# A change to a kernel

A Trainium2 kernel in raw Bass. Each change is traced through the code before it is run; then its result is given, and at the end why.

## The inputs

The reference program's inputs, by name, type and shape:

~~~text
x: float32 [625, 512]
src: int32 [10000]
dst: int32 [10000]
edge_attr_64: float32 [10000, 64]
edge_weight: float32 [10000]
node_vec1: float32 [625, 1]
L0_gnn_W_e: float32 [8, 512, 64]
L0_gnn_W_r: float32 [8, 512, 64]
L0_gnn_a: float32 [8, 320]
L0_ffn_w_gate: float32 [1408, 512]
L0_ffn_w_up: float32 [1408, 512]
L0_ffn_w_down: float32 [512, 1408]
L1_gnn_Wm: float32 [512, 256]
L1_gnn_bm: float32 [256]
L1_gnn_W1: float32 [512, 128]
L1_gnn_b1: float32 [128]
L1_gnn_gamma: float32 [128]
L1_gnn_beta: float32 [128]
L1_gnn_W2: float32 [128, 512]
L1_gnn_b2: float32 [512]
L1_ffn_gate_w: float32 [512, 8]
L1_ffn_W1: float32 [8, 512, 64]
L1_ffn_W2: float32 [8, 64, 512]
L1_ffn_W3: float32 [8, 512, 64]
L2_gnn_Ws: float32 [3, 576, 512]
L2_gnn_bs: float32 [3, 512]
L2_gnn_gammas: float32 [3, 512]
L2_gnn_betas: float32 [3, 512]
L2_ffn_Wg: float32 [512, 8]
L2_ffn_W1: float32 [8, 512, 64]
L2_ffn_b1: float32 [8, 64]
L2_ffn_W2: float32 [8, 64, 512]
L2_ffn_b2: float32 [8, 512]
L3_gnn_f_w1: float32 [64, 16]
L3_gnn_f_b1: float32 [16]
L3_gnn_f_w2: float32 [16, 16]
L3_gnn_f_b2: float32 [16]
L3_gnn_s1_w: float32 [4, 16, 512]
L3_gnn_s1_b: float32 [4, 512]
L3_gnn_b1_w: float32 [4, 16, 512]
L3_gnn_b1_b: float32 [4, 512]
L3_gnn_wq: float32 [4, 512, 512]
L3_gnn_bq: float32 [4, 512]
L3_gnn_wk: float32 [4, 512, 512]
L3_gnn_bk: float32 [4, 512]
L3_gnn_wv: float32 [4, 512, 512]
L3_gnn_bv: float32 [4, 512]
L3_gnn_wo: float32 [4, 512, 512]
L3_gnn_bo: float32 [4, 512]
L3_gnn_s2_w: float32 [4, 16, 512]
L3_gnn_s2_b: float32 [4, 512]
L3_gnn_b2_w: float32 [4, 16, 512]
L3_gnn_b2_b: float32 [4, 512]
L3_gnn_m_w1: float32 [4, 512, 512]
L3_gnn_m_b1: float32 [4, 512]
L3_gnn_m_w2: float32 [4, 512, 512]
L3_gnn_m_b2: float32 [4, 512]
L3_ffn_gate_w: float32 [8, 512]
L3_ffn_biases: float32 [8]
L3_ffn_w1: float32 [8, 512, 1024]
L3_ffn_w3: float32 [8, 512, 1024]
L3_ffn_w2: float32 [8, 1024, 512]
L3_ffn_sw1: float32 [512, 1024]
L3_ffn_sw3: float32 [512, 1024]
L3_ffn_sw2: float32 [1024, 512]
~~~

## The kernel

This version passes the check below. Parts that the changes do not touch are left out, as marked.

~~~python
from contextlib import ExitStack, contextmanager
import numpy as np
import concourse.bass as bass
from concourse import mybir
F32, F32R, BF16, I16, I32, U32 = (mybir.dt.float32, mybir.dt.float32r, mybir.dt.bfloat16,
                                  mybir.dt.int16, mybir.dt.int32, mybir.dt.uint32)
ALU, ACT, AX = mybir.AluOpType, mybir.ActivationFunctionType, mybir.AxisListType
N, E, D = 625, 10000, 512
P, NT = 125, 5
ET = E // P
GROUPS = ET // 4
CHUNKS = GROUPS // 2
PAIR_ROWS = 128 * 3053
K4 = D // 128
HEADS0, DH0 = 8, 64
HEADS3 = 4
BLOCKS = 4
# ... lines 18 to 22 left out
STEPS = 10
MARKS = ET // STEPS
# ... lines 25 to 32 left out
SHARED_1 = NT + 2 * SLOTS_X
LAST_UNIT = SHARED_1 + NT
# ... lines 35 to 40 stand in the diff
R_END = 4736
class Tally:
    def __init__(self, engine):
        self.engine, self.count, self.turn, self.per, self.base = engine, {}, None, {}, {}
    def add(self, sem, n=1):
        self.count[sem.name] = self.count.get(sem.name, 0) + n
        return self.now(sem)
    def now(self, sem):
        c = self.count.get(sem.name, 0)
        if self.turn is None:
            return c
        return self.turn * self.per.get(sem.name, 0) + c
# ... lines 53 to 55 left out
        self.turn, self.per, before = turn, per, dict(self.count)
# ... lines 57 to 115 left out
def bcast(row, at, n, parts):
    return row[bass.ds(at, n)].partition_broadcast(parts)
class Slot:
    def __init__(self, ap, filled, taken):
        self.ap, self.filled, self.taken = ap, filled, taken
class Slots:
    def __init__(self, slots, tally):
        self.slots, self.tally, self.turn = slots, tally, {"T": 0, "W": 0, "N": 0}
# ... lines 124 to 127 left out
        before = None if first else self.tally.now(s.filled)
        return s, self.tally.add(s.filled), before
    def skip(self, **kinds):
        for kind, n in kinds.items():
            for _ in range(n):
                self.next(kind)
    def align(self):
        self.turn = {"T": 0, "W": 0, "N": 0}
def program(nc, a, out, loops):
    ctx = ExitStack()
    def sb(name, shape, dt=F32):
        return ctx.enter_context(nc.sbuf_tensor(name, shape, dt))
# ... lines 140 to 142 left out
    def sem(name):
        return ctx.enter_context(nc.semaphore(name))
# ... lines 145 to 149 left out
    with ctx:
        X = sb("X", [128, NT, D])
        Y = sb("Y", [128, NT, D])
        HRT_LOW = passing("HRT_LOW", [128, 4, N + 1], F32R)
        XT = sb("XT", [128, K4 * N + 4])[:, 0:K4 * N].rearrange("p (c n) -> p c n", c=K4)
        with nc.sbuf_tensor("WR_left", [128, 2 * K4 * D], F32):
            LEFT = passing("LEFT", [128, 2, 2, 4, P], F32R)
        WR = sb("WR", [128, 2, 3, K4 * D])
# ... lines 158 to 170 left out
        MODW = sb("MODW", [128, 4, D])
        BR = sb("BR", [128, 3, D])
        CS = sb("CS", [128, C_END])
        PC = sb("PC", [128, 3 * K4 * BLOCKS])
        FW = sb("FW", [64, 16 + 128 + 1])
        FB2 = sb("FB2", [128, 1])
# ... lines 177 to 191 left out
        IDST_ROWS = sb("IDST", [128, ET], U32)
        IDST = IDST_ROWS[0:P, :]
        SIDX = sb("SIDX", [128, ET], U32)
        FS_ROWS = sb("FS", [128, 9 * ET])
        FS = FS_ROWS[0:P, :].rearrange("p (r e) -> p r e", r=9)
# ... lines 197 to 199 left out
        U = sb("U", [P, NT, HEADS0])
        UP = sb("UP", [P, NT, HEADS0, 2])
        SH = sb("SH", [P, 2, HEADS0, 2])
        SLOPES = sb("SLOPES", [P, 2])
# ... lines 204 to 212 stand in the diff
        UVT = sb("UVT", [128, 3, 4 * HEADS0])
        HT_, XL_, PT_, KT_, V_, PR_ = 0, 2500, 5060, 8185, 10745, 13305
# ... lines 215 to 217 left out
        with nc.sbuf_tensor("AR_parts", [128, HR_], F32):
            HR = passing("HR", [128, NT, HEADS0, 2, DH0], F32R)
# ... lines 220 to 224 left out
        def view(at, parts, *shape, dt=F32):
            n = 1
            for s in shape:
                n *= s
            words = n if dt in (F32, I32, U32) else (n + 1) // 2
            v = AR[0:parts, at:at + words]
            if dt != F32:
                v = v.bitcast(dt)[:, 0:n]
            if len(shape) == 1:
                return v
            names = "abc"[:len(shape)]
            return v.rearrange(f"p ({' '.join(names)}) -> p {' '.join(names)}",
                               **{k: s for k, s in zip(names[1:], shape[1:])})
# ... lines 238 to 242 left out
        V = view(V_, P, NT, D)
        PRB = view(PR_, P, NT, N)
        ROWS = view(PR_, P, R_END)
        HOT = [HOT0, HOT1]
        IDB = [view(12696 + 2000 * b, 128, 2, 1000, dt=I32) for b in range(2)]
        APART = [view(16696 + 250 * b, P, 4 * P, dt=BF16) for b in range(4)]
        SAME = [view(500 * b, P, MARKS, P, dt=BF16) for b in range(2)]
        THIRD = WR[:, 0, 2, :]
        SRC_ROWS, DST_ROWS = (THIRD[0:ET, P * i:P * (i + 1)].bitcast(I32) for i in range(2))
        WEIGHT_ROWS, KEYT, EXP_ROWS = (THIRD[0:ET, P * i:P * (i + 1)] for i in range(2, 5))
        V3 = THIRD[:, 640:1024].rearrange("p (c n) -> p c n", c=K4)
# ... lines 254 to 259 stand in the diff
              for b in range(4)]
        ZB = YF[0:P, 2276:2532].bitcast(BF16)
        FIRST = WR[:, 0, 0, :]
# ... lines 263 to 268 left out
        SUMS_IN = [MODW[0:P, 1:4, :].rearrange("p a b -> p (a b)")[:, 0:2 * N].rearrange(
            "p (q c) -> p q c", c=2), BR[0:P, :, :].rearrange("p a b -> p (a b)")[:, 0:2 * N].rearrange(
            "p (q c) -> p q c", c=2)]
        TWICE = BR[0:1, 1:3, :].rearrange("p a b -> p (a b)")
# ... lines 273 to 295 left out
        SP0 = [view(HT_ + 625 * b, P, N) for b in range(4)]
        PTS = [view(HR_ + 2 * NT * D + 5000 + 625 * b, P, NT, P) for b in range(2)]
        SG = [view(PT_ + 625 * b, 128, N) for b in range(2)]
        ROW = [view(PT_ + 1250 + 512 * b, P, D) for b in range(2)]
        MF = view(KT_, P, NT, 256)
        HB = view(V_, P, NT, 128)
        HBT = view(V_ + 640, 128, N)
        GE = [[view(PT_ + 1250 + 512 * (2 * b + i), P, D) for i in range(2)] for b in range(2)]
        EMB = view(PT_, 64, N)
        EMN = view(PT_ + 625, 64, N)
        EMR = view(PT_ + 1250, 64, N)
# ... lines 307 to 313 stand in the diff
        SCL = [[WR[:, 0, 1, 1024 + D * b:1024 + D * (b + 1)] for b in range(2)]] + 2 * [
            [BR[:, 1 + b, :] for b in range(2)]]
        ID = CS[:, C_ID:C_ID + 128]
        SEL = CS[0:8, C_SEL:C_SEL + D]
        def wm(s, j, n=D):
            return WR[:, s, j, :].rearrange("p (c n) -> p c n", c=K4)[:, :, 0:n]
        PS = ctx.enter_context(nc.psum_tensor("PS", [128, 8 * BANK], F32))
        slots = {}
        for kind, at, size in (("T", 0, BANK), ("W", 2 * BANK, 2 * BANK), ("N", 6 * BANK, BANK)):
            slots[kind] = [Slot(PS[:, at + k * size:at + (k + 1) * size], sem(f"filled_{kind}{k}"),
# ... lines 324 to 327 left out
        x_in, consts_in, index_in, arow_in, small_in = map(sem, (
            "x_in", "consts_in", "index_in", "arow_in", "small_in"))
        loaded = [sem("weights_in_0"), sem("weights_in_1")]
# ... lines 331 to 333 left out
        vector_step = sem("vector_step")
        start_done = sem("pool_constants")
# ... lines 336 to 341 stand in the diff
        weighed_ready = sem("weighed_ready")
        scattered = sem("scores_scattered")
        sums_scattered = [sem(f"sums_scattered_{b}") for b in range(2)]
        clear_row_ready, sums_cleared = sem("clear_row_ready"), sem("sums_cleared")
        scores_cleared = sem("scores_cleared")
        keys_ready, totals_ready = sem("keys_ready"), sem("totals_ready")
# ... lines 348 to 391 left out
        def loads(sp):
            n = Tally("sp")
            sp.dma_start(CS[:, :], a["consts"]).then_inc(consts_in, 16)
            for lo, hi in zip(WIDE_ROWS, WIDE_ROWS[1:]):
                sp.dma_start(X[lo:hi, :, :], a["x"].rearrange("(t p) d -> p t d", p=P)[lo:hi])\
                  .then_inc(x_in, 16)
            batch = [0]
            def load(mats):
# ... lines 400 to 403 left out
                for dst, src in mats:
                    sp.dma_start(dst, src).then_inc(loaded[k % 2], 16)
                    landed[k % 2] += 16
            def mat(s, j, name, at=None):
# ... lines 408 to 413 stand in the diff
                    sp.dma_start(IDB[j % 2][:, r, :], bcast(ids, 1000 * j, 1000, 128))\
                      .then_inc(ids_in[j % 2], 16)
# ... lines 416 to 420 left out
            for b in range(2):
                sp.dma_start(pair_sums[b].rearrange("(p q) c -> p (q c)", p=128)
                             .rearrange("p (a q) -> p a q", a=2),
                             FLAT[1].unsqueeze(1).broadcast_to([128, 2, 3053])).then_inc(sums_cleared, 16)
            edge_ids(0)
            edge_ids(1)
# ... lines 427 to 432 stand in the diff
            for g in range(4):
                edge_rows(g)
# ... lines 435 to 468 left out
            sp.dma_start(ROWS, bcast(a["rows"], 0, R_END, P)).then_inc(rows_in, 16)
# ... lines 470 to 482 left out
            def mlp_rows(i):
# ... lines 484 to 486 left out
                sp.dma_start(BR[0:P, 2, :], bcast(a["brow"], i * 3 * D + 2 * D, D, P)).then_inc(br2_in, 16)
            sp.dma_start(EMN, bcast(a["noise"], 0, N, 64)).then_inc(noise_in, 16)
            sp.wait_ge(mod_split, 1)
            for q in range(4):
                sp.dma_start(x_slots[512 * q:512 * (q + 1), :].rearrange("(p s) d -> p s d", p=128),
                             MODW[:, :, :]).then_inc(slots_zeroed, 16)
            sp.dma_start(x_slots[2048:2048 + 128, :], MODW[:, 0, :]).then_inc(slots_zeroed, 16)
            sp.wait_ge(slots_zeroed, 16 * 5)
            k0 = batch[0]
            with sp.Fori(0, BLOCKS) as i:
# ... lines 497 to 499 left out
                for j in range(3):
                    sp.dma_start(WR[:, 1, j, :], a["qkv"][bass.ds(i * 3 + j, 1)].rearrange(
                        "a p n -> (a p) n")).then_inc(loaded[1], 16)
# ... lines 503 to 505 left out
                for j in range(3):
                    sp.dma_start(WR[:, 0, j, :], a["omm"][bass.ds(i * 3 + j, 1)].rearrange(
                        "a p n -> (a p) n")).then_inc(loaded[0], 16)
# ... lines 509 to 549 left out
        def _(sp):
            loads(sp)
            for t in range(NT):
                sp.wait_ge(out_ready, t + 1)
                sp.dma_start(out[P * t:P * (t + 1), :], X[0:P, t, :]).then_inc(out_done, 16)
            sp.wait_ge(out_done, 16 * NT)
        @block.tensor
        def _(pe):
            n = Tally("pe")
            psum = Slots(slots, n)
            mm = nc.tensor.matmul
            def fill(kind):
                s, _, before = psum.next(kind)
                if before is not None:
                    pe.wait_ge(s.taken, before)
                return s
            def weights(s, mats):
                pe.wait_ge(loaded[s], n.add(loaded[s], 16 * mats))
            def weights_done():
                pe.drain().then_inc(weights_used, 1)
            def wide(s, parts, terms, lhs, rhs):
                for c0, c1 in ((0, MAIN), (MAIN, N)):
                    for k in range(terms):
                        last = mm(s.ap[0:parts, c0:c1], lhs(k), rhs(k)[:, c0:c1],
                                  start=(k == 0), stop=(k == terms - 1))
                last.then_inc(s.filled, 1)
# ... lines 576 to 579 left out
            def tile(t):
                return slice(P * t, P * (t + 1))
# ... lines 582 to 591 left out
            def transpose_y():
                turn_y(y_ready)
            def all_taken(kinds):
                for kind in kinds:
                    for s in slots[kind]:
                        pe.wait_ge(s.taken, n.now(s.filled))
# ... lines 598 to 609 left out
            def project_narrow(w, t, cols=D, extra=()):
                s = fill("N")
                narrow(s, cols, list(extra) + [(XT[:, k, tile(t)], w[:, k, 0:cols]) for k in range(K4)])
            pe.wait_ge(consts_in, 16)
            pe.wait_ge(start_done, 9)
            s = fill("N")
            pe.wait_ge(layer_ready, n.add(layer_ready))
            nc.tensor.transpose(s.ap[0:1, 0:ET], SM[0:ET, 0:1], ID[0:ET, 0:ET]).then_inc(s.filled, 1)
            s = fill("N")
            pe.wait_ge(layer_ready, n.add(layer_ready))
            mm(s.ap[0:ET, 0:1], ONES[0:1, 0:ET], SM[0:1, 1:2], start=True, stop=True).then_inc(s.filled, 1)
# ... lines 621 to 638 stand in the diff
                s = fill("W")
                for keys, taken in marked:
                    pe.wait_ge(keys.taken, taken)
                for k in range(MARKS):
                    last = mm(s.ap[0:P, 4 * k:4 * k + 4], SAME[i % 2][:, k, :], CWP[:, MARKS * i + k, :],
                              start=True, stop=True)
                last.then_inc(s.filled, 1)
            for i in range(STEPS):
                marked = [keys_of_tiles(2 * i), keys_of_tiles(2 * i + 1)]
                if i:
                    totals(i - 1, before)
                before = marked
# ... lines 651 to 670 stand in the diff
            def zero(banks):
                for at, size in banks:
                    mm(PS[0:128, at:at + size], ZB[:, 0:128], ZB[:, 0:size], start=True,
                       stop=False, skip_group_check=True)
            def close(banks):
                for at, size in banks:
                    last = mm(PS[0:128, at:at + size], ZB[:, 0:128], ZB[:, 0:size], start=False,
# ... lines 678 to 721 left out
            def quantized(u):
                for k, (j, c, width) in enumerate(groups_of(u)):
                    g = fill("T")
                    pe.wait_ge(absw_ready, n.add(absw_ready))
                    mm(g.ap[:, 0:width], ONES[:, :], AW[u][k % 2][:, 0:width], start=True, stop=True)\
                        .then_inc(g.filled, 1)
                    yield
# ... lines 729 to 735 stand in the diff
                s = fill("T")
                for h in range(4):
                    last = mm(s.ap[:, P * h:P * (h + 1)], SPREAD[:, 4 * q + h, :],
                              HRT[4 * q + h][:, tile(t)].bitcast(F32), start=True, stop=True)
                last.then_inc(s.filled, 1)
                left_at.append((s, n.now(s.filled)))
            def raw(k):
                u, h = divmod(k, 4)
# ... lines 744 to 851 left out
            for t in range(NT):
                s = fill("T")
                pe.wait_ge(layer_ready, n.add(layer_ready))
                nc.tensor.transpose(s.ap[:, 0:P], HB[:, t, :], ID[0:P, 0:P]).then_inc(s.filled, 1)
# ... lines 856 to 861 left out
            pe.wait_ge(small_in, 16 * SMALLS)
# ... lines 863 to 902 left out
            pe.wait_ge(s.taken, n.now(s.filled))
# ... lines 904 to 1012 left out
            def down(k):
# ... lines 1014 to 1016 left out
                n, rows = sum_of(k), rows_of(k)
# ... lines 1018 to 1066 left out
        def _(act):
            n = Tally("act")
            psum = Slots(slots, n)
            fn = nc.scalar.activation
            def take(kind):
                s, k, _ = psum.next(kind)
                act.wait_ge(s.filled, k)
                return s
            def tile(t):
                return slice(P * t, P * (t + 1))
# ... lines 1077 to 1098 stand in the diff
                    fn(XT[:, :, tile(t)], s.ap[:, 0:4 * P].rearrange("p (c n) -> p c n", c=K4), ACT.Copy)\
                        .then_inc(s.taken, 1)
# ... lines 1101 to 1107 left out
            for t in range(NT):
                s = take("N")
                fn(HR[0:P, t, :, 0, :], s.ap[0:P, :].rearrange("p (h d) -> p h d", d=DH0), ACT.Copy)
                fn(Y[0:P, t, :], s.ap[0:P, :], ACT.Copy).then_inc(s.taken, 1)
# ... lines 1112 to 1123 stand in the diff
                    act.wait_ge(ids_in[g // 2 % 2], 32 * (g // 4 + 1))
                if q >= 4:
# ... lines 1126 to 1141 left out
            act.wait_ge(weights_used, 1)
            apart(0)
# ... lines 1144 to 1149 stand in the diff
                        apart(q + 1)
                    from_hot(q)
                    if k == 0:
# ... lines 1153 to 1155 left out
                        fn(S1[g % PARTS][:, :, 0:64], ER[g % 4], ACT.Copy).then_inc(high_ready, 1)
                    if k == 2:
                        act.wait_ge(edge_read, g + 1)
                        fn(S1[g % PARTS][:, :, 64:128], ERR[b], ACT.Copy).then_inc(middle_ready, 1)
                    if k == 4:
                        act.wait_ge(last_ready, g + 1)
                        fn(S2[g % PARTS][:, :, 0:64], ERR[b], ACT.Copy).then_inc(low_ready, 1)
# ... lines 1163 to 1177 left out
            fn(EA2[0:65, :], PS[0:65, 4 * BANK:4 * BANK + N], ACT.Copy).then_inc(graph_taken, 1)
            done = [0]
            def quantized(u, late=False):
# ... lines 1181 to 1188 left out
                act.wait_ge(loaded[(u + 1) % 2], n.now(loaded[(u + 1) % 2]) + 48)
# ... lines 1190 to 1215 left out
            def bent(k):
# ... lines 1217 to 1220 left out
                fn(BENT[k % 4], SP0[k % 4], ACT.Relu, bias=U[:, t, h:h + 1]).then_inc(bent_ready, 1)
# ... lines 1222 to 1227 left out
            def turned_head(k):
                act.wait_ge(heads_turned, k + 1)
                fn(PTS[k % 2], TURNED[:, :, 0:P], ACT.Copy).then_inc(heads_taken, 1)
            HEADS_ALL = NT * HEADS0
            left(0)
            left(1)
            for k in range(4):
# ... lines 1235 to 1241 stand in the diff
                if k + 3 < HEADS_ALL:
                    exp_scores(k + 3)
# ... lines 1244 to 1254 left out
            for s in slots["N"]:
                act.wait_ge(s.filled, n.now(s.filled))
            psum.align()
            def ffn_unit(chunks=K4, scaled=False, between=lambda: None):
# ... lines 1259 to 1267 left out
                if scaled:
                    for t in range(NT):
                        s = take("T")
                        fn(CT8[:, tile(t)], s.ap[0:8, 0:P], ACT.Copy).then_inc(s.taken, 1)
# ... lines 1272 to 1285 left out
            for f in range(4):
                s = take("W")
                fn(HT[:, f, :], s.ap[:, 0:N], ACT.Copy).then_inc(s.taken, 1)
            psum.skip(N=NT)
            for t in range(NT):
                s = take("T")
                fn(HBT[:, tile(t)], s.ap[:, 0:P], ACT.Copy).then_inc(s.taken, 1)
# ... lines 1293 to 1302 left out
            for l in range(3):
                for f in range(K4):
                    s = take("W")
                    fn(HT[:, f, :], s.ap[:, 0:N], ACT.Copy).then_inc(s.taken, 1)
# ... lines 1307 to 1326 left out
            act.wait_ge(small_in, 16 * SMALLS)
            fn(ZC, s.ap[0:16, 0:N], ACT.Silu, bias=FW[0:16, 144:145]).then_inc(s.taken, 1)
            s = take("W")
            act.wait_ge(emb_ready, 2)
            fn(COND4[:, :], s.ap[:, 0:N], ACT.Identity, bias=FB2[:, 0:1]).then_inc(s.taken, 1)
            act.wait_ge(s.taken, n.now(s.filled))
            fn(CONDR[:, :], COND4[:, :], ACT.Copy).then_inc(cond_rounded, 1)
            psum.align()
            def round_weights(j, rows_in_):
                act.wait_ge(rows_in_, n.add(rows_in_, 64))
                fn(MODR[:, :, :], MODW[:, j:j + 2, :], ACT.Copy).then_inc(mod_rounded, 1)
            with act.Fori(0, BLOCKS) as i, n.loop(i, BLOCKS, loops, "block"):
# ... lines 1339 to 1342 left out
                for h in range(HEADS3):
                    psum.skip(W=1)
                    s = take("W")
                    fn(KT[:, h, :], s.ap[:, 0:N], ACT.Identity,
                       bias=PC[:, bass.ds(i * 12 + 4 + h, 1)]).then_inc(s.taken, 1)
# ... lines 1348 to 1356 left out
                for h in range(HEADS3):
# ... lines 1358 to 1371 left out
                    fn(XT[:, h, :], s.ap[:, 0:N], ACT.Copy).then_inc(s.taken, 1)
                psum.skip(N=NT, W=NT)
                transpose_y()
                for m in range(K4):
                    s = take("W")
                    fn(HT[:, m, :], s.ap[:, 0:N], ACT.Relu,
                       bias=PC[:, bass.ds(i * 12 + 8 + m, 1)]).then_inc(s.taken, 1)
# ... lines 1379 to 1386 left out
            def turned_copy(n, dst, rows):
                act.wait_ge(turned, n + 1)
                fn(dst[:, :, 0:rows], bank(n % 2, 128, K4 * rows).rearrange("p (c n) -> p c n", c=K4),
                   ACT.Copy).then_inc(turned_taken, 1)
# ... lines 1391 to 1394 left out
            for k in range(LAST_UNIT + 1):
# ... lines 1396 to 1409 left out
                if k and not is_shared(k - 1) and (k - 1 - ROUTED_0) % 2 == 1:
# ... lines 1411 to 1414 left out
                    fn(YO[s % 2], bank(6 + sum_of(k - 1) % 2, ROWS_A_SLOT), ACT.Copy).then_inc(sum_copied, 1)
        @block.gpsimd
        def _(pool):
# ... lines 1418 to 1430 left out
            def inverse_roots(tiles=range(NT)):
                for t in tiles:
                    pool.wait_ge(var_ready, n.add(var_ready))
# ... lines 1434 to 1439 stand in the diff
                if m % MARKS == 0:
                    pool.wait_ge(totals_ready, m // MARKS + 1)
# ... lines 1442 to 1454 left out
                    in_=TS[:, m % SCORES_AHEAD, :], in_offset=None).then_inc(scattered, 16)
            for m in range(ET + LEAD):
                if m < ET:
                    add_sums(m)
                if m >= LEAD:
                    put_scores(m - LEAD)
            def signed(u):
                for k, (j, c, width) in enumerate(groups_of(u)):
                    w = wm((u + 1) % 2, j)[:, c, 0:width]
# ... lines 1464 to 1547 left out
        def _(dve):
# ... lines 1549 to 1551 left out
            def take(kind):
                s, k, _ = psum.next(kind)
                dve.wait_ge(s.filled, k)
                return s
            def step(ins):
                ins.then_inc(vector_step, 1)
                dve.wait_ge(vector_step, n.add(vector_step))
# ... lines 1559 to 1564 left out
            def tile(t):
                return slice(P * t, P * (t + 1))
            def stats(t, src):
                step(v.bn_stats(ST[:, t, :], src))
                carry()
                step(v.bn_aggr(MV[:, t, :], ST[:, t, :]))
                v.tensor_scalar(VE[:, t:t + 1], MV[:, t, 1:2], 1e-5, None, ALU.add).then_inc(var_ready, 1)
# ... lines 1572 to 1574 left out
            def norm_y(t):
                norm(t, Y[0:P, t, :], X[0:P, t, :]).then_inc(y_ready, 1)
                n.add(y_ready)
            def followed(first, second):
                for t in range(NT + 1):
                    if t < NT:
                        first(t)
                    if t:
                        second(t - 1)
            def add_to_stream(t, s, scalar=None, dst=X):
# ... lines 1585 to 1590 left out
                dve.wait_ge(s.taken, n.now(s.filled))
            v.memset(FLAT[1], 0.0).then_inc(clear_row_ready, 1)
            v.memset(FLAT[0], NEG).then_inc(clear_row_ready, 1)
# ... lines 1594 to 1621 stand in the diff
            dve.wait_ge(s.taken, n.now(s.filled))
            step(v.tensor_copy(CWP[:, :, 1], FS[:, 0, :]))
            step(v.tensor_tensor(FS[:, 5, :], FS[:, 0, :], CWP[:, :, 1], ALU.subtract))
# ... lines 1625 to 1633 stand in the diff
                    for k in range(4):
                        m = 4 * q + k
                        last = v.scalar_tensor_tensor(
                            SAME[i % 2][:, m % MARKS, :], s.ap[0:P, P * k:P * (k + 1)], FS[:, 2, m:m + 1],
                            CS[0:P, C_TRI:C_TRI + P], ALU.is_equal, ALU.mult)
                    last.then_inc(s.taken, 1)
                dve.wait_ge(s.taken, n.now(s.filled))
                at = slice(MARKS * i, MARKS * (i + 1))
                step(v.tensor_reduce(FS[:, 3, at], SAME[i % 2], AX.X, ALU.max))
                step(v.tensor_tensor(FS[:, 8, at], FS[:, 3, at], FS[:, 4, at], ALU.mult))
                step(v.tensor_tensor(SIDX[0:P, at], FS[:, 8, at], FS[:, 2, at], ALU.add))
            def total(i):
                at = slice(MARKS * i, MARKS * (i + 1))
                s = take("W")
                found = s.ap[0:P, 0:4 * MARKS].rearrange("p (m c) -> p m c", c=4)
                step(v.tensor_reduce(FS[:, 5, at], found[:, :, 1:4], AX.X, ALU.add))
# ... lines 1650 to 1659 stand in the diff
                s, k, _ = psum.next("N")
                dve.wait_ge(s.taken, k)
# ... lines 1662 to 1689 stand in the diff
                    dve.wait_ge(ids_in[g // 2 % 2], 32 * (g // 4 + 1))
                dve.wait_ge(from_ready, q + 1)
                v.scalar_tensor_tensor(
                    HOT[g % 2][0:P, k, :], IDB[g // 2 % 2][0:P, 1, 500 * (g % 2):500 * (g % 2 + 1)],
                    NODE[:, 0, k:k + 1], FROM[q % 4], ALU.is_equal, ALU.subtract).then_inc(hot_built, 1)
            def weighed(m):
                dve.wait_ge(diff_taken, m + 1)
                v.tensor_tensor(Z[m % 4], Z[m % 4], MODW[0:P, 0, :], ALU.mult).then_inc(weighed_ready, 1)
            def scored(m):
# ... lines 1699 to 1701 left out
                v.tensor_reduce(TS[0:P, m % SCORES_AHEAD, :], Z[m % 4].rearrange("p (h d) -> p h d", d=DH0),
                                AX.X, ALU.add).then_inc(score_ready, 1)
# ... lines 1704 to 1741 left out
                v.tensor_tensor(G[:, t, :], one[:, :, 1], two[:, :, 1], ALU.add).then_inc(sums_merged, 1)
            for g in range(GROUPS + 1):
# ... lines 1744 to 1749 stand in the diff
                onehot(m)
# ... lines 1751 to 1764 left out
            for lo in (0, DH0):
                rows = slice(lo, lo + DH0)
                v.tensor_tensor(
# ... lines 1768 to 1770 left out
                    ALU.mult).then_inc(uv_ready, 1)
            psum.skip(T=2 * NT)
            def left(u):
# ... lines 1774 to 1777 left out
                v.tensor_tensor(LEFT[:, u % 2, 1, :, :], s.ap[:, 0:4 * P].rearrange("p (h n) -> p h n", h=4),
                                LEFT[:, u % 2, 0, :, :].bitcast(F32), ALU.subtract).then_inc(s.taken, 1)
# ... lines 1780 to 1814 left out
            def add_heads(t):
# ... lines 1816 to 1824 left out
                dve.wait_ge(s.taken, n.now(s.filled))
# ... lines 1826 to 1856 left out
            def ffn_unit(chunks=K4, scaled=None, scalar=None, after=None, between=lambda: None):
# ... lines 1858 to 1867 left out
                if scaled:
                    dve.wait_ge(b.taken, n.now(b.filled))
# ... lines 1870 to 1898 left out
            def hidden(t):
# ... lines 1900 to 1902 left out
                dve.wait_ge(s.taken, n.now(s.filled))
# ... lines 1904 to 1930 left out
            def logits():
# ... lines 1932 to 1934 left out
                dve.wait_ge(s.taken, n.now(s.filled))
            def softmax_of_two():
                v.tensor_tensor(TW[:, :, 0], M8[:, :, 1], M8[:, :, 0], ALU.subtract).then_inc(negmax_ready, 1)
# ... lines 1938 to 1949 left out
            def normed(t):
                norm(t, XL[:, t, :], X[0:P, t, :]).then_inc(layer_ready, 1)
# ... lines 1952 to 1973 left out
            v.memset(MODW[:, :, :], 0.0).then_inc(mod_split, 1)
# ... lines 1975 to 1992 left out
            for t in range(NT + 1):
                if t < NT:
                    if t >= 2:
                        dve.wait_ge(y_ready, n.now(y_ready))
# ... lines 1997 to 2027 left out
            def split_weights(j):
                dve.wait_ge(mod_rounded, n.add(mod_rounded))
                v.tensor_tensor(MODR[64:128, :, :], MODW[64:128, j:j + 2, :],
                                MODR[64:128, :, :].bitcast(F32), ALU.subtract).then_inc(mod_split, 1)
            def modulated_norm(t):
                if True:
# ... lines 2034 to 2038 left out
                    dve.wait_ge(s.taken, n.now(s.filled))
                    v.tensor_copy(SM[:, 4:5], SM[:, 3:4]).then_inc(y_ready, 1)
                    n.add(y_ready)
            with dve.Fori(0, BLOCKS) as i, n.loop(i, BLOCKS, loops, "block"):
# ... lines 2043 to 2053 left out
                def maxima(h):
                    probs = G if h % 2 == 0 else PRB
                    for t in range(NT):
# ... lines 2057 to 2061 left out
                        dve.wait_ge(s.taken, n.now(s.filled))
# ... lines 2063 to 2112 left out
            v.tensor_scalar(HOME, CS[:, C_I8:C_I8 + 8], float(ROWS_A_SLOT), None, ALU.mult).then_inc(tables_ready, 1)
# ... lines 2114 to 2116 left out
            dve.wait_ge(small_in, 16 * SMALLS)
# ... lines 2118 to 2185 left out
            for k in range(LAST_UNIT + 1):
                if k < LAST_UNIT:
                    rows, b = rows_of(k), k % 2
# ... lines 2189 to 2285 left out
~~~

## The check

Each version is built for the chip and then run in the instruction-level simulator with its race detector on. The run must end, and the outputs must be finite and agree with the reference within bounds. A version can fail by a data race, a semaphore race, a deadlock, NaN or inf, wrong values, a read of memory that it has not written, or a refusal by the build. The simulator fills memory that was never written with NaN and refuses most reads of bytes that still belong to an earlier tile.

## Change 1, to the kernel above

~~~diff
--- before.py
+++ after.py
@@ -35,6 +35,7 @@
 RING = 14
 HOTS = 4
 PARTS = 3
+ROWS_FILL = STEPS // 2 + 1
 C_ID, C_TRI, C_I8, C_FREQ, C_SHIFT, C_FRAC, C_DUMP, C_SEL = 0, 128, 253, 261, 262, 263, 264, 265
 C_END = C_SEL + D
 R_BM, R_B1, R_G1, R_BE1, R_B2, R_G2, R_BE2, R_FB1 = 0, 256, 384, 512, 640, 1152, 2688, 4224
@@ -204,9 +205,8 @@
         BENT_SPARE = sb("BENT_SPARE", [P, N])
         VROW = sb("VROW", [96, N], BF16)
         PRODUCT = sb("PRODUCT", [128, HEADS0])
-        PICK = sb("PICK", [96, HEADS0], BF16)
+        PICK = sb("PICK", [96, 32], BF16)
         HM = sb("HM", [P, 2, 4, HEADS0])
-        UV = sb("UV", [128, K4, 16])
         WG = sb("WG", [128, 3, K4, 8])
         BI = sb("BI", [P, 8])
         TWOS = sb("TWOS", [8, P])
@@ -254,6 +254,11 @@
         FROM = [THIRD[0:P, 1024 + 250 * b:1274 + 250 * b].bitcast(BF16) for b in range(4)]
         Z = [WR[0:P, 0, 1, D * b:D * (b + 1)] for b in range(4)]
         REST = G_ROWS[0:96, 0, :]
+        NODE_ROWS = BENT_SPARE[0:96, :]
+        KEY_PARTS = [THIRD[0:ET, 1024 + 64 * r:1087 + 64 * r].bitcast(BF16)[:, 0:P] for r in range(3)]
+        KEY_REST = THIRD[0:ET, 1216:1216 + P]
+        KEYS = view(17696, 96, 3, P, dt=BF16)
+        TERMS = [WR[:, 1, k, :].rearrange("p (c n) -> p c n", c=K4) for k in range(3)]
         YF = Y[:, :, :].rearrange("p a b -> p (a b)")
         OD = [YF[0:P, 313 * b:313 * (b + 1)].bitcast(BF16)[:, 0:N] for b in range(HOTS)]
         ER = [YF[0:P, 1252 + 256 * b:1252 + 256 * (b + 1)].rearrange("p (a b) -> p a b", a=4)
@@ -307,7 +312,6 @@
         ZC = view(PT_ + 1875, 16, N)
         COND4 = EA2
         CT8 = view(V_, 8, N)
-        WTMP = view(HT_, 128, K4, D)
         ROW0 = [FIRST[:, D * b:D * (b + 1)] for b in range(4)]
         AW = [ROW0[0:2]] + 2 * [[MODW[:, b, :] for b in range(2)]]
         SGN = [ROW0[2:4]] + 2 * [[MODW[:, 2 + b, :] for b in range(2)]]
@@ -336,6 +340,7 @@
         var_ready, rstd_ready = sem("var_ready"), sem("rstd_ready")
         y_ready = sem("y_ready")
         uv_ready, hr_split = sem("uv_ready"), sem("hr_split")
+        terms_ready, row_part_ready = sem("terms_ready"), sem("row_part_ready")
         ids_in = [sem(f"edge_ids_in_{b}") for b in range(2)]
         apart_ready, from_ready, hot_built = sem("apart_ready"), sem("from_ready"), sem("hot_built")
         diff_filled, diff_taken, score_ready = sem("diff_filled"), sem("diff_taken"), sem("score_ready")
@@ -408,6 +413,11 @@
                 src = a[name] if at is None else a[name][at]
                 return WR[:, s, j, :], src
             load([mat(0, 1, "W_r"), mat(0, 0, "W_e")])
+            sp.dma_start(IDST[:, :], a["dst_p"].bitcast(U32)).then_inc(arow_in, 16)
+            for b in range(2):
+                sp.dma_start(TWICE.rearrange("p (h b d) -> p h b d", h=HEADS0, b=2)[:, :, b, :],
+                             bcast(a["arow"], 3 * D, D, 1).rearrange("p (h d) -> p h d", d=DH0))\
+                  .then_inc(arow_in, 16)
             def edge_ids(j):
                 for r, name in enumerate(("src_p", "dst_p")):
                     ids = a[name].rearrange("p e -> (p e)")
@@ -427,6 +437,15 @@
             sp.dma_start(pair_scores.rearrange("(p q) h -> p (q h)", p=128)
                          .rearrange("p (a q) -> p a q", a=8),
                          FLAT[0].unsqueeze(1).broadcast_to([128, 8, 3053])).then_inc(scores_cleared, 16)
+            for j in range(3):
+                sp.dma_start(WG[:, j], a[f"gate_{j}"].rearrange("p (c n) -> p c n", c=K4))\
+                  .then_inc(small_in, 16)
+            sp.dma_start(BI[:, :], bcast(a["biases"], 0, 8, P)).then_inc(small_in, 16)
+            sp.dma_start(PC[:, :], a["columns"]).then_inc(small_in, 16)
+            sp.dma_start(FW[:, 0:16], a["f_w1"]).then_inc(small_in, 16)
+            sp.dma_start(FW[0:16, 16:145], a["f_w2"]).then_inc(small_in, 16)
+            sp.dma_start(FB2[:, :], a["f_b2x4"]).then_inc(small_in, 16)
+            sp.wait_ge(uv_ready, 1)
             load([mat(1, 0, "gate", 0), mat(1, 1, "up", 0), mat(1, 2, "down", 0)])
             sp.wait_ge(hr_split, NT)
             sp.wait_ge(apart_ready, 1)
@@ -621,18 +640,20 @@
             s = fill("N")
             pe.wait_ge(keys_ready, 1)
             nc.tensor.transpose(s.ap[0:P, 0:ET], KEYT, ID[0:ET, 0:ET]).then_inc(s.filled, 1)
+            transpose_y()
             s = fill("N")
             pe.wait_ge(exp_ready, n.add(exp_ready))
             nc.tensor.transpose(s.ap[0:P, 0:ET], EXP_ROWS, ID[0:ET, 0:ET]).then_inc(s.filled, 1)
-            transpose_y()
             weights(0, 2)
             we, wr = wm(0, 0), wm(0, 1)
             def keys_of_tiles(q):
                 s = fill("T")
+                if q == 0:
+                    pe.wait_ge(keys_ready, 2)
                 for k in range(4):
-                    m = 4 * q + k
-                    last = mm(s.ap[0:P, P * k:P * (k + 1)], ID[0:ET, m:m + 1].broadcast_to([ET, P]),
-                              KEYT, start=True, stop=True)
+                    part, row = divmod(4 * q + k, 32)
+                    last = mm(s.ap[0:P, P * k:P * (k + 1)], PICK[:, row:row + 1].broadcast_to([96, P]),
+                              KEYS[:, part, :], start=True, stop=True)
                 last.then_inc(s.filled, 1)
                 return s, n.now(s.filled)
             def totals(i, marked):
@@ -651,20 +672,21 @@
                 project_narrow(wr if i < NT else we, i % NT)
             totals(STEPS - 1, before)
             pe.wait_ge(uv_ready, 1)
-            s = fill("N")
-            for t in range(NT):
-                for k in range(K4):
-                    last = mm(s.ap[0:P, 8 * t:8 * t + 8], XT[:, k, tile(t)], UV[:, k, 0:8],
-                              start=(k == 0), stop=(k == K4 - 1))
-            last.then_inc(s.filled, 1)
-            s = fill("W")
-            wide(s, 96, K4, lambda k: V3[:, k, :], lambda k: XT[:, k, :])
+            rows = fill("W")
+            wide(rows, 96, K4, lambda k: V3[:, k, :], lambda k: XT[:, k, :])
+            rows_at = n.now(rows.filled)
             weights_done()
             s = fill("N")
-            pe.wait_ge(arow_in, 80)
+            pe.wait_ge(arow_in, 96)
             for h in range(HEADS0):
                 last = mm(s.ap[:, h:h + 1], TWICE[:, 128 * h:128 * (h + 1)], ONES[0:1, 0:1],
                           start=True, stop=True)
+            last.then_inc(s.filled, 1)
+            s = fill("N")
+            pe.wait_ge(rows.taken, rows_at)
+            for t in range(NT):
+                last = nc.tensor.transpose(s.ap[0:P, 16 * t:16 * (t + 1)], NODE_ROWS[0:16, tile(t)],
+                                           ID[0:16, 0:16])
             last.then_inc(s.filled, 1)
             all_taken("N")
             ea = [(2 * BANK, MAIN), (3 * BANK, TAIL), (4 * BANK, MAIN), (5 * BANK, TAIL)]
@@ -729,7 +751,8 @@
             left_at = []
             def left(u):
                 if u == 0:
-                    pe.wait_ge(uv_ready, 3)
+                    pe.wait_ge(uv_ready, 5)
+                    pe.wait_ge(row_part_ready, 3)
                 if u >= 2 * NT:
                     return
                 t, q = divmod(u, 2)
@@ -1077,22 +1100,10 @@
             for rows, name in ((SRC_ROWS, "src_p"), (DST_ROWS, "dst_p"), (WEIGHT_ROWS, "edge_weight")):
                 act.dma_start(rows, a[name].rearrange("p e -> (p e)").rearrange("(m q) -> m q", q=P))\
                    .then_inc(index_in, 16)
-            act.dma_start(IDST[:, :], a["dst_p"].bitcast(U32)).then_inc(index_in, 16)
             act.dma_start(MODW[:, 1:3, :], bcast(a["arow"], 0, 2 * D, 128).rearrange(
                 "p (a b) -> p a b", a=2)).then_inc(arow_in, 16)
             act.dma_start(MODW[:, 0, :], bcast(a["arow"], 2 * D, D, 128)).then_inc(arow_in, 16)
-            for b in range(2):
-                act.dma_start(TWICE.rearrange("p (h b d) -> p h b d", h=HEADS0, b=2)[:, :, b, :],
-                              bcast(a["arow"], 3 * D, D, 1).rearrange("p (h d) -> p h d", d=DH0))                   .then_inc(arow_in, 16)
             act.dma_start(BR[:, 0, :], bcast(a["arow"], 4 * D, D, 128)).then_inc(arow_in, 16)
-            for j in range(3):
-                act.dma_start(WG[:, j], a[f"gate_{j}"].rearrange("p (c n) -> p c n", c=K4))\
-                   .then_inc(small_in, 16)
-            act.dma_start(BI[:, :], bcast(a["biases"], 0, 8, P)).then_inc(small_in, 16)
-            act.dma_start(PC[:, :], a["columns"]).then_inc(small_in, 16)
-            act.dma_start(FW[:, 0:16], a["f_w1"]).then_inc(small_in, 16)
-            act.dma_start(FW[0:16, 16:145], a["f_w2"]).then_inc(small_in, 16)
-            act.dma_start(FB2[:, :], a["f_b2x4"]).then_inc(small_in, 16)
             def transpose_y():
                 for t in range(NT):
                     s = take("T")
@@ -1112,12 +1123,18 @@
             for t in range(NT):
                 s = take("N")
                 fn(HE[:, t, :], s.ap[0:P, :], ACT.Copy).then_inc(s.taken, 1)
-            psum.skip(T=ET // 4, W=STEPS + 1)
-            s = take("N")
-            fn(U[:, :, :], s.ap[0:P, 0:8 * NT].rearrange("p (t h) -> p t h", t=NT), ACT.Copy)\
-                .then_inc(s.taken, 1)
+            psum.skip(T=ET // 4, W=STEPS)
+            s = take("W")
+            fn(NODE_ROWS, s.ap[0:96, 0:N], ACT.Copy)
+            fn(VROW[:, :], s.ap[0:96, 0:N], ACT.Copy).then_inc(s.taken, 1)
+            act.wait_ge(s.taken, n.now(s.filled))
             s = take("N")
             fn(PRODUCT[:, :], s.ap[:, 0:HEADS0], ACT.Copy).then_inc(s.taken, 1)
+            s = take("N")
+            fn(U[:, :, :], s.ap[0:P, 0:16 * NT].rearrange("p (t c) -> p t c", t=NT)[:, :, 8:16], ACT.Copy)\
+                .then_inc(s.taken, 1)
+            act.wait_ge(s.taken, n.now(s.filled))
+            act.wait_ge(uv_ready, 1)
             def apart(q):
                 g, k = divmod(q, NT)
                 if k == 0 and g % 2 == 0:
@@ -1144,6 +1161,14 @@
             for g in range(GROUPS):
                 b = g % 2
                 m = 4 * (g - 1)
+                if g == 2:
+                    act.wait_ge(uv_ready, 2)
+                    for r in (1, 2):
+                        fn(VROW[32 * r:32 * (r + 1), :], REST[32 * r:32 * (r + 1), :], ACT.Copy)\
+                            .then_inc(row_part_ready, 1)
+                if g == 4:
+                    act.wait_ge(uv_ready, 3)
+                    fn(VROW[64:96, :], REST[64:96, :], ACT.Copy).then_inc(row_part_ready, 1)
                 for k in range(NT):
                     q = NT * g + k
                     if q + 1 < NT * GROUPS:
@@ -1235,7 +1260,7 @@
                 bent(k)
                 if k:
                     exp_scores(k - 1)
-            act.wait_ge(uv_ready, 3)
+            act.wait_ge(uv_ready, 5)
             ahead = quantized(0, late=True)
             turned_head(0)
             for k in range(HEADS_ALL):
@@ -1434,6 +1459,11 @@
                     g.tensor_tensor(RSTD[:, t:t + 1], VE[:, t:t + 1], HALF[:, :], ALU.pow)\
                         .then_inc(rstd_ready, 1)
             inverse_roots()
+            pool.wait_ge(arow_in, 96)
+            pool.wait_ge(loaded[0], 32)
+            for k, (w, r) in enumerate(((0, MODW[:, 1, :]), (1, BR[:, 0, :]), (0, MODW[:, 2, :]))):
+                g.tensor_tensor(TERMS[k], wm(0, w), r.unsqueeze(1).broadcast_to([128, K4, D]), ALU.mult)\
+                 .then_inc(terms_ready, 1)
             def add_sums(m):
                 if m == 0:
                     pool.wait_ge(sums_cleared, 32)
@@ -1594,28 +1624,41 @@
             v.memset(TS[:, :, :], 0.0)
             v.memset(CW[:, :, :], 0.0)
             v.memset(CWP[:, :, 0:1], 1.0)
+            v.memset(KEYS, 0.0)
             step(v.memset(V3, 0.0))
             dve.wait_ge(start_done, 9)
-            dve.wait_ge(index_in, 64)
+            dve.wait_ge(index_in, 48)
             v.scalar_tensor_tensor(KEYT, SRC_ROWS, float(N), DST_ROWS, ALU.mult, ALU.add).then_inc(keys_ready, 1)
             v.reduce_max(SM[0:ET, 0:1], WEIGHT_ROWS, AX.X).then_inc(layer_ready, 1)
+            dve.wait_ge(keys_ready, 1)
+            step(v.tensor_copy(KEY_PARTS[0], KEYT))
+            step(v.tensor_tensor(KEY_REST, KEYT, KEY_PARTS[0], ALU.subtract))
             s = take("N")
             v.reduce_max(SM[0:1, 2:3], s.ap[0:1, 0:ET], AX.X).then_inc(s.taken, 1)
             dve.wait_ge(s.taken, n.now(s.filled))
             v.tensor_scalar(SM[0:1, 1:2], SM[0:1, 2:3], 0.0, None, ALU.max).then_inc(layer_ready, 1)
             n.add(layer_ready, 2)
+            step(v.tensor_copy(KEY_PARTS[1], KEY_REST))
+            step(v.tensor_tensor(KEY_REST, KEY_REST, KEY_PARTS[1], ALU.subtract))
             s = take("N")
             v.tensor_scalar(SM[0:ET, 3:4], s.ap[0:ET, 0:1], -1.0, None, ALU.mult).then_inc(s.taken, 1)
-            v.tensor_copy(FS[:, 1, :], IDST[:, :])
+            step(v.tensor_copy(KEY_PARTS[2], KEY_REST))
             dve.wait_ge(consts_in, 16)
+            for r in range(3):
+                v.tensor_copy(PICK[32 * r:32 * (r + 1), :], CS[32 * r:32 * (r + 1), C_ID + 32 * r:C_ID + 32 * (r + 1)])
+                for part, rows in ((0, 32), (1, 32), (2, 16)):
+                    last = v.tensor_copy(KEYS[32 * r:32 * r + rows, part, :],
+                                         KEY_PARTS[r][32 * part:32 * part + rows, :])
+            last.then_inc(keys_ready, 1)
             step(v.tensor_copy(SIDX[:, :], CS[:, C_DUMP:C_DUMP + 1].broadcast_to([128, ET])))
-            for r in range(3):
-                v.tensor_copy(PICK[32 * r:32 * (r + 1), :], CS[32 * r:32 * (r + 1), C_ID + 32 * r:C_ID + 32 * r + 8])
             s = take("N")
             v.tensor_copy(FS[:, 2, :], s.ap[0:P, 0:ET]).then_inc(s.taken, 1)
             dve.wait_ge(s.taken, n.now(s.filled))
             step(v.tensor_scalar(FS[:, 4, :], FS[:, 2, :], -1.0, CS[0:P, C_DUMP:C_DUMP + 1],
                                  ALU.mult, ALU.add))
+            dve.wait_ge(x_in, 32)
+            followed(lambda t: stats(t, X[0:P, t, :]), norm_y)
+            psum.skip(T=NT)
             n.add(exp_ready)
             s = take("N")
             v.tensor_copy(FS[:, 0, :], s.ap[0:P, 0:ET]).then_inc(s.taken, 1)
@@ -1625,9 +1668,8 @@
             step(v.tensor_copy(CWP[:, :, 2], FS[:, 5, :]))
             step(v.tensor_tensor(FS[:, 5, :], FS[:, 5, :], CWP[:, :, 2], ALU.subtract))
             step(v.tensor_copy(CWP[:, :, 3], FS[:, 5, :]))
-            dve.wait_ge(x_in, 32)
-            followed(lambda t: stats(t, X[0:P, t, :]), norm_y)
-            psum.skip(T=NT)
+            dve.wait_ge(arow_in, 96)
+            v.tensor_copy(FS[:, 1, :], IDST[:, :])
             def mark(i):
                 for q in (2 * i, 2 * i + 1):
                     s = take("T")
@@ -1650,10 +1692,22 @@
                 v.tensor_scalar(CW[0:P, at, 0], found[:, :, 0], 1.0, None, ALU.add).then_inc(s.taken, 1)
                 dve.wait_ge(s.taken, n.now(s.filled))
                 v.tensor_tensor(CW[0:P, at, 1], FS[:, 5, at], FS[:, 0, at], ALU.add).then_inc(totals_ready, 1)
+            def node_terms(k):
+                dve.wait_ge(terms_ready, k + 1)
+                step(v.tensor_reduce(UVT[:, k, :], TERMS[k].rearrange("p c (h d) -> p (c h) d", d=DH0),
+                                     AX.X, ALU.add))
+                if k < 2:
+                    return
+                part = [UVT[:, j, :].rearrange("p (c h) -> p c h", c=K4) for j in range(3)]
+                for r in range(3):
+                    v.tensor_tensor(V3[:, :, 32 * r:32 * r + 8], part[2], part[1], ALU.add)
+                v.tensor_tensor(V3[:, :, 8:16], part[0], part[1], ALU.subtract).then_inc(uv_ready, 1)
             for i in range(STEPS):
                 mark(i)
                 if i:
                     total(i - 1)
+                if 5 <= i < 8:
+                    node_terms(i - 5)
                 if i < NT:
                     continue
                 t = i - NT
@@ -1662,28 +1716,7 @@
                 v.tensor_tensor(HR[0:P, t, :, 1, :], Y[0:P, t, :].rearrange("p (h d) -> p h d", d=DH0),
                                 HR[0:P, t, :, 0, :].bitcast(F32), ALU.subtract).then_inc(hr_split, 1)
             total(STEPS - 1)
-            psum.skip(N=NT)
-            dve.wait_ge(arow_in, 80)
-            dve.wait_ge(loaded[0], 32)
-            for k, (w, r) in enumerate(((0, MODW[:, 1, :]), (1, BR[:, 0, :]), (0, MODW[:, 2, :]))):
-                step(v.tensor_tensor(WTMP, wm(0, w), r.unsqueeze(1).broadcast_to([128, K4, D]),
-                                     ALU.mult))
-                step(v.tensor_reduce(UVT[:, k, :], WTMP.rearrange("p c (h d) -> p (c h) d", d=DH0),
-                                     AX.X, ALU.add))
-            part = [UVT[:, k, :].rearrange("p (c h) -> p c h", c=K4) for k in range(3)]
-            for r in range(3):
-                v.tensor_tensor(V3[:, :, 32 * r:32 * r + 8], part[2], part[1], ALU.add)
-            v.tensor_tensor(UV[:, :, 0:8], part[0], part[1], ALU.subtract).then_inc(uv_ready, 1)
-            psum.skip(N=2)
-            s = take("W")
-            dve.wait_ge(sums_cleared, 32)
-            step(v.tensor_copy(VROW[:, :], s.ap[0:96, 0:N]))
-            v.tensor_tensor(REST, s.ap[0:96, 0:N], VROW[:, :], ALU.subtract).then_inc(s.taken, 1)
-            dve.wait_ge(s.taken, n.now(s.filled))
-            v.tensor_copy(VROW[32:64, :], REST[32:64, :])
-            step(v.tensor_copy(VROW[64:96, :], REST[64:96, :]))
-            step(v.tensor_tensor(REST[64:96, :], REST[64:96, :], VROW[64:96, :], ALU.subtract))
-            v.tensor_copy(VROW[64:96, :], REST[64:96, :])
+            psum.skip(N=NT + 2, W=1)
             def hot(q):
                 g, k = divmod(q, NT)
                 if k == 0 and g % 2 == 0:
@@ -1744,6 +1777,13 @@
                 m = 4 * (g - 1)
                 hots(g, (0, 1))
                 high_rest(g)
+                if g == 1:
+                    dve.wait_ge(slots["W"][STEPS % 2].taken, ROWS_FILL)
+                    v.tensor_tensor(REST, NODE_ROWS, VROW[:, :], ALU.subtract).then_inc(uv_ready, 1)
+                if g == 3:
+                    dve.wait_ge(row_part_ready, 2)
+                    v.tensor_tensor(REST[64:96, :], REST[64:96, :], VROW[64:96, :], ALU.subtract)\
+                     .then_inc(uv_ready, 1)
                 tile_scores(m)
                 hots(g, (2, 3))
                 middle_rest(g)
~~~

### Trace

1. The diff in order, without judgement.
- `ROWS_FILL = STEPS // 2 + 1` = 6.
- `PICK` grows to [96, 32]. `UV` and `WTMP` go.
- New views: `NODE_ROWS` (`BENT_SPARE`), `KEY_PARTS` and `KEY_REST` (`THIRD`), `KEYS` (AR 17696), `TERMS` (WR slot 1).
- New semaphores: `terms_ready`, `row_part_ready`.
- SP takes over the `IDST`, `TWICE` and small loads, and waits `uv_ready` 1 before the gate load.
- PE: `transpose_y` moves before the exp transpose; keys come from bf16 parts; U comes from transposed rows.
- ACT: copies rows, `PRODUCT` and `U`; refines `VROW` at g = 2 and 4.
- Pool: three products into `TERMS`.
- DVE: key splitting, norms earlier, `node_terms`, and `REST` written at g = 1 and 3.

2. Are the load counts still right? `arow_in` gets MODW 1:3, MODW 0 and BR 0 from ACT, and IDST and two TWICE halves from SP: 6 × 16 = 96. PE, pool and DVE wait 96, the full total. `index_in` keeps three loads, so 48. `small_in` still gets 3 + 1 + 1 + 2 + 1 = 8 loads. `FS[:, 1, :]` reads `IDST` after the 96.

3. Do the split keys give the same numbers? A key is below 625 × 625 = 390625, under 2^19, so three bf16 parts hold it exactly. `KEY_PARTS` r occupies words 1024+64r to 1087+64r, 126 bf16 cut to 125; `KEY_REST` ends at 1341. V3 ends at 1024, so there is no overlap; `FROM` uses the words later, after ACT's `act.wait_ge(uv_ready, 1)`. For tile m = 0, part 0 row 0; m = 37, part 1 row 5; m = 79, part 2 row 15. `PICK[:, row]` is one at rows row, 32+row and 64+row, so the product adds the three parts. The 16 unused rows of part 2 are cleared by `v.memset(KEYS, 0.0)`. PE waits `keys_ready` 2, incremented by the last copy.

4. Does `KEYS` have room? n = 375, 188 words, 17696 to 17884. `APART` ends at 17696 and `ROWS` reaches 18041. The value of `HR_` is on a line left out, so whether HR starts below 17884 cannot be settled here.

5. Could moving the norms block something? DVE goes through `stats` and `norm_y`, needing pool's `inverse_roots`, which comes on pool before its waits on `arow_in` and `loaded[0]`. PE then transposes Y and ACT drains T. The exp fill is the fourth N fill on that list, reusing the slot of the second, already taken by DVE. No cycle appears, whichever of exp and `transpose_y` ACT does first.

6. Are `TERMS` ordered? Pool waits `arow_in` 96 and `loaded[0]` 32, then writes 4 × 512 = 2048 words per matrix of slot 1. DVE at i = 5, 6, 7 waits `terms_ready` 1, 2, 3 and reduces to `UVT`. The gate load into slot 1 follows `sp.wait_ge(uv_ready, 1)`, which comes after the third reduction. Nothing on pool before those products needs the gate load. SBUF operands are legal for GpSimd.

7. Do the PSUM turns agree? Ten totals fill W slots 0, 1, 0, 1 and so on; the eleventh fill, `rows`, is slot 0 for the sixth time, so `ROWS_FILL` 6 on `slots["W"][0]` matches. PE then fills N with the product, then the transposes; ACT takes in the same order. DVE skips N = NT + 2 and W = 1, which is the same total as before. `U` reads columns 8:16 of each 16, and V3 columns 8:16 hold part[0] − part[1], as UV did. The non-zero rows 8 to 15 of `VROW` are multiplied by zeros in `PICK[:, h]` for h below 8.

8. One wait weakens: `uv_ready` 1 now precedes `total(9)`, whose result is in W slot 1, banks 4 and 5, which `ea` names. The zeroing call and any wait before it are in left-out lines, so this stays open.

9. `VROW` refinement. DVE at g = 1 writes `REST` and raises `uv_ready` to 2; ACT at g = 2 copies rows 32:64 and 64:96 (`row_part_ready` 2); DVE at g = 3 subtracts (`uv_ready` 3); ACT at g = 4 copies (`row_part_ready` 3). The later pair makes 4 and 5, and PE waits 5 and 3. ACT's wait at g = 2 needs only DVE's first part of g = 1, fed by ACT's g = 1 work. No cycle shows, and two-input operands start in the same quadrant.

10. Who else uses the bytes of `REST`? It is `G_ROWS[0:96, 0, :]`. The removed block had `dve.wait_ge(sums_cleared, 32)` directly before `VROW` and `REST` were written. `VROW` is a tensor of its own, so the wait can only have protected `REST`. `sums_cleared` counts two DMAs that read `FLAT[1]`, a [128, 3053] source. The definition of `FLAT` is left out, but that wait points to `FLAT[1]` lying in `G_ROWS`. This is inference, though a strong one.

11. Does the new place inherit that order? In the new block at g = 1 DVE waits only `slots["W"][STEPS % 2].taken`, an ACT increment behind PE and DVE work. Pool waits `sums_cleared` 32 in `add_sums(0)`, but `terms_ready` is raised before that. No printed signal from pool to DVE after that wait precedes the `REST` write; `tile_scores(0)` comes after it.

12. Could `ids_in` cover it? `hots(0)` waits `ids_in[0]` at 32, and `edge_ids(0)` is issued on SP after both clears. Whether that later count covers the clears is not settled here: the Trainium skill's DMA page states that completion is not FIFO per issuing engine, and that only the full count of 16 shows that all of a DMA's data has landed. The printed SP lines between the clears and `sp.wait_ge(uv_ready, 1)` contain no wait on `sums_cleared`; `edge_rows` has a hidden body. So no printed wait on `sums_cleared` orders the DMA read of `FLAT[1]` before the DVE write of `REST`. The clears would probably have finished by then in time, but a detector of ordering does not count that.

13. Weighing. Arithmetic, counts and slot turns close. The dropped `sums_cleared` wait may leave a write against a DMA source, the leading fault; next are bank 4 and 5 zeroing and the start of HR, both unseen. The forecast is a data race on `REST` against the clearing DMAs, with real doubt because the placing of `FLAT` is hidden and other hidden waits may cover it.

Verdict before the run: it fails with a data race (chance of passing: 45 in 100).

### Result

The version passed the check. It also gave the right result on a Trainium2 chip.

## Why change 1 passed

A near version failed with a data race:

~~~text
RaceCondition: Serialization hazard (Pool instruction with Q7 core 4 reading SBUF partitions 64-79 then Pool instruction with Q7 core 0 reading SBUF partitions 64-79): the earlier instruction completes at semaphore $149 >= 240 and engine Pool has only waited for $149 >= 224 when the current instruction issues; two Q7 cores both reading, or both writing, the same 16 SBUF partitions at the same time can corrupt data and hang the Pool engine (seen on trn2 hardware). Make the Pool engine wait for the earlier instruction's completion before it issues the current one.
Earlier instruction:
[cut]
~~~

From that version to this one (the hunks that bear on the fault; 3 others are left out):

~~~diff
--- before.py
+++ after.py
@@ -1464,13 +1465,4 @@
                 g.tensor_tensor(TERMS[k], wm(0, w), r.unsqueeze(1).broadcast_to([128, K4, D]), ALU.mult)\
                  .then_inc(terms_ready, 1)
-            def rest_of_rows(step):
-                if step == 0:
-                    rows = slots["W"][STEPS % 2]
-                    pool.wait_ge(rows.taken, ROWS_FILL)
-                    g.tensor_tensor(REST, NODE_ROWS, VROW[:, :], ALU.subtract).then_inc(terms_ready, 1)
-                else:
-                    pool.wait_ge(row_part_ready, 2)
-                    g.tensor_tensor(REST[64:96, :], REST[64:96, :], VROW[64:96, :], ALU.subtract)\
-                     .then_inc(terms_ready, 1)
             def add_sums(m):
                 if m == 0:
@@ -1495,6 +1487,4 @@
                 if m < ET:
                     add_sums(m)
-                if m in (20, 28):
-                    rest_of_rows((m - 20) // 8)
                 if m >= LEAD:
                     put_scores(m - LEAD)
@@ -1788,4 +1778,11 @@
                 hots(g, (0, 1))
                 high_rest(g)
+                if g == 1:
+                    dve.wait_ge(slots["W"][STEPS % 2].taken, ROWS_FILL)
+                    v.tensor_tensor(REST, NODE_ROWS, VROW[:, :], ALU.subtract).then_inc(uv_ready, 1)
+                if g == 3:
+                    dve.wait_ge(row_part_ready, 2)
+                    v.tensor_tensor(REST[64:96, :], REST[64:96, :], VROW[64:96, :], ALU.subtract)\
+                     .then_inc(uv_ready, 1)
                 tile_scores(m)
                 hots(g, (2, 3))
~~~

The second row refinement could most easily have broken. `REST[64:96, :]` starts at partition 64, and here DVE does it, in program order: `v.tensor_tensor(REST[64:96, :], REST[64:96, :], VROW[64:96, :], ALU.subtract)`. DVE has no Q7 cores, so it cannot meet the hazard in the message.

The near version ran that subtraction on Pool, from `rest_of_rows((m - 20) // 8)` at m = 28; the call at m = 20 is step 0, the subtraction over the whole of `REST`. Counted from start partition 64, core 0 reads partitions 64-79; an instruction starting at partition 0 has core 4 there. The rule comes from the message: Pool must wait for the earlier instruction's completion. It had waited for 224, not 240. The earlier one is likely the scatter of `add_sums(28)`: if tiles alternate over the two `sums_scattered` semaphores, tile 28 is the fifteenth even tile, and 15 × 16 = 240. The pair is cut from the message.

The DVE handoffs hold. `ROWS_FILL` is 6, the sixth use of W slot 0, after ACT wrote `NODE_ROWS` and `VROW`. `uv_ready` 2 and 3 guard the ACT copies, and `row_part_ready` 2 guards the second subtraction. The three operands of that subtraction start in one quadrant.

The trace in hindsight. Step 13 went wrong, and step 10 rests on an inference. Step 10 says the removed `dve.wait_ge(sums_cleared, 32)` "can only have protected `REST`" and so places `FLAT[1]` in `G_ROWS`. A wait that stood before a write does not show that the bytes overlap, nor that no other order covers them. `REST = G_ROWS[0:96, 0, :]` is printed and no printed line places `FLAT`, so this belonged with the open questions, as in steps 4 and 8. Steps 11 and 12 find no printed wait on `sums_cleared` that orders the write after the clears, but step 13 raised that to the leading fault. The pass shows that the checker found no such race; it does not show which of the two reasons applies.

Step 9 names DVE for the partition-64 subtraction but checks only its semaphores and quadrants; no step asked what the choice of engine means for the Q7 cores. The printed `v.tensor_tensor(REST[64:96, :], ...)` shows DVE, which closes the Q7 hazard for this subtraction.

The counts in the other steps stand.

To carry over. When an elementwise operation on a slice starting at partition 64 moves between Pool and DVE, check on Pool which Q7 core reaches each 16 partitions and whether Pool has waited for every earlier Pool instruction that reads, or that writes, the same 16 partitions from another core to complete. A removed wait between a DMA's read and an engine's write in SBUF shows a data race only once the two byte ranges are shown to overlap and no other order covers them.
